# A change to a kernel

A Trainium2 kernel in Tile for eight cores. Each change is traced through the code before it is run; then its result is given, and at the end why.

## The inputs

From the reference program:

~~~python
kernel_name = 'mk_vit_tower_d1_tok_img1024_r4_9f3988'
~~~

The reference program's inputs, by name, type and shape, before any split over the cores:

~~~text
x: bfloat16 [4, 512, 256, 4]
L0_tok_weight: bfloat16 [256, 4]
L0_tok_weighted_sum: bfloat16 [256, 256]
L0_attn_W_qkv: bfloat16 [256, 768]
L0_attn_b_qkv: bfloat16 [768]
L0_attn_W_proj: bfloat16 [256, 256]
L0_attn_b_proj: bfloat16 [256]
L0_ffn_Wr: bfloat16 [256, 8]
L0_ffn_br: bfloat16 [8]
L0_ffn_W1: bfloat16 [8, 256, 1024]
L0_ffn_b1: bfloat16 [8, 1024]
L0_ffn_W2: bfloat16 [8, 1024, 256]
L0_ffn_b2: bfloat16 [8, 256]
~~~

## The kernel

This version passes the check below.

~~~python
import contextlib
import numpy as np
import ml_dtypes
from concourse import mybir
import concourse.bass as bass
from concourse.kernels.custom_comms import mesh
F = mybir.dt.float32
B = mybir.dt.bfloat16
I32 = mybir.dt.int32
AF = mybir.ActivationFunctionType
OP = mybir.AluOpType
AX = mybir.AxisListType
GROUPS = [list(range(8))]
BF = ml_dtypes.bfloat16
def input_shard_spec():
    return {"x": (("core_a", "core_b"), None, None, None)}
def _slopes():
    s = np.array([2.0 ** (-0.5 * (i + 1)) for i in range(16)], np.float32)
    return s.astype(BF).astype(np.float32)
def _constants():
    sl = _slopes()
    iloc = np.arange(256, dtype=np.float32)
    qc = np.zeros((2, 128, 4, 256), np.float32)
    kc = np.zeros((128, 4, 512), np.float32)
    for h in range(16):
        t, r = h // 4, 32 * (h % 4)
        for par in range(2):
            qc[par, r + 16, t, 128:] = sl[h]
            qc[par, r + 17, t, 128:] = -iloc[128:]
            qc[par, r + 18, t, :] = par * sl[h]
            qc[par, r + 19, t, :] = -iloc * par
        kc[r + 16, t, 0:128] = iloc[:128]
        kc[r + 17, t, 0:128] = sl[h]
        kc[r + 18, t, 256:] = iloc - 256
        kc[r + 19, t, 256:] = sl[h]
    p = np.arange(128)
    tri = np.minimum(p[None, :] - p[:, None], 0).astype(np.float32)
    slopes = np.array([2.0 ** (-0.5 * (i + 1)) for i in range(16)])
    decay = np.exp(slopes[None, :, None] * np.minimum(p[:, None, None] - p[None, None, :], 0)).astype(np.float32)
    eye = np.eye(128, dtype=np.float32)
    upper = (p[:, None] < p[None, :]).astype(np.float32)
    iota1 = np.broadcast_to(np.arange(1, 257, dtype=np.float32), (128, 256))
    misc = np.concatenate([eye, tri, upper, iota1], axis=1)
    pmask = np.zeros((8, 128, 8), np.float32)
    for r in range(8):
        pmask[r, :, :r] = 1.0
    return qc, kc, decay, misc, pmask
def kernel(tc, ins, outs):
    nc = tc.nc
    qc_np, kc_np, se_np, misc_np, pmask_np = _constants()
    qc_d = nc.inline_tensor(qc_np.astype(BF), name="c_qc")
    kc_d = nc.inline_tensor(kc_np.astype(BF), name="c_kc")
    se_d = nc.inline_tensor(se_np.astype(BF), name="c_se")
    misc_d = nc.inline_tensor(misc_np.astype(BF), name="c_misc")
    pmask_d = nc.inline_tensor(pmask_np, name="c_pmask")
    xin = ins["x"][:, :, :, :].rearrange("b t i d -> (b t) (i d)")
    with (
        tc.tile_pool(name="sb", bufs=1) as sb,
        tc.tile_pool(name="wk", bufs=2) as wk,
        nc.allow_non_contiguous_dma(reason="small bias vectors"),
        contextlib.ExitStack() as phase,
    ):
        pbig = phase.enter_context(tc.tile_pool(name="pbig", bufs=2, space=bass.MemoryType.PSUM))
        psm = phase.enter_context(tc.tile_pool(name="psm", bufs=2, space=bass.MemoryType.PSUM))
        pacc = phase.enter_context(tc.tile_pool(name="pacc", bufs=2, space=bass.MemoryType.PSUM))
        def big(shape, dt=F):
            return pbig.tile(shape, dt, name="big", tag="big")
        def sm(shape, dt=F):
            return psm.tile(shape, dt, name="sm", tag="sm")
        def acc(shape, dt=F):
            return pacc.tile(shape, dt, name="acc", tag="acc")
        ET = mybir.EngineType
        pid = nc.sync.partition_id()
        half = pid % 2
        identt = sb.tile([128, 128], B, name="identt")
        wsb = sb.tile([128, 2, 256], B, name="wsb")
        wsm = sb.tile([128, 2, 4], B, name="wsm")
        xs = [sb.tile([128, 2, 1024], B, name=f"x{hf}") for hf in range(2)]
        wqkv = sb.tile([128, 2, 768], B, name="wqkv")
        qc = sb.tile([128, 4, 256], B, name="qc")
        kc = sb.tile([128, 4, 512], B, name="kc")
        decay = sb.tile([128, 16, 128], B, name="decay")
        misc = sb.tile([128, 640], B, name="misc")
        bv = sb.tile([128, 2], B, name="bv")
        wproj = sb.tile([128, 2, 256], B, name="wproj")
        bproj = sb.tile([1, 256], B, name="bproj")
        bpc = sb.tile([128, 2], B, name="bpc")
        br = sb.tile([128, 8], B, name="br")
        wr = sb.tile([128, 2, 8], B, name="wr")
        pmask = sb.tile([128, 8], F, name="pmask")
        b1p = sb.tile([128, 1024], B, name="b1p")
        b2p = sb.tile([8, 256], B, name="b2p")
        w1 = [sb.tile([128, 2, 1024], B, name=f"w1_{e}") for e in range(8)]
        w2 = [sb.tile([128, 8, 256], B, name=f"w2_{e}") for e in range(8)]
        bqkv = ins["L0_attn_b_qkv"]
        junk = sb.tile([128, 512], B, name="junk")
        brow = sb.tile([1, 2, 16, 32], B, name="brow")
        quarter = sb.tile([1, 2], B, name="quarter")
        nc.vector.memset(junk[:], 0.0)
        nc.vector.memset(brow[:], 0.0)
        nc.vector.memset(quarter[:, 0:1], 0.25)
        nc.vector.memset(quarter[:, 1:2], 1.0)
        oT = sb.tile([128, 2, 768], B, name="oT")
        SW = sb.tile([128, 2, 768], B, name="SW")
        nc.vector.memset(b1p[:], 0.0)
        nc.vector.memset(SW[:], 0.0)
        wqk = sb.tile([128, 2, 2, 16, 32], B, name="wqk")
        nc.gpsimd.memset(wqk[:], 0.0)
        with tc.manual_schedule(engines={ET.SP}):
            nc.scalar.dma_start(out=identt[:], in_=misc_d[:, 0:128])
            nc.scalar.dma_start(out=wsb[:], in_=ins["L0_tok_weighted_sum"][:, :].rearrange("(b p) i -> p b i", p=128))
            nc.scalar.dma_start(out=wsm[:], in_=ins["L0_tok_weight"][:, :].rearrange("(b p) d -> p b d", p=128))
            for t in range(2):
                nc.sync.dma_start(out=xs[0][:, t, :], in_=xin[bass.ds(half * 256 + t * 128, 128), :])
            nc.sync.dma_start(out=xs[1][:], in_=xin[bass.ds((1 - half) * 256, 256), :].rearrange("(t p) f -> p t f", p=128))
            nc.scalar.dma_start(out=wqkv[:], in_=ins["L0_attn_W_qkv"][:, :].rearrange("(b p) f -> p b f", p=128))
            nc.sync.dma_start(out=qc[:], in_=qc_d[bass.ds(half, 1), :, :, :].rearrange("o p t q -> p (o t) q"))
            nc.scalar.dma_start(out=brow[:, :, :, 0:16], in_=bqkv[0:512].rearrange("(o w h d) -> o w h d", o=1, w=2, d=16))
            nc.sync.dma_start(out=kc[:], in_=kc_d[:, :, :])
            nc.sync.dma_start(out=bv[:], in_=bqkv[512:768].rearrange("(b p) -> p b", p=128))
            nc.sync.dma_start(out=decay[:], in_=se_d[:, :, :])
            nc.sync.dma_start(out=misc[:, 128:640], in_=misc_d[:, 128:640])
            nc.sync.dma_start(out=wproj[:], in_=ins["L0_attn_W_proj"][:, :].rearrange("(b p) f -> p b f", p=128))
            nc.sync.dma_start(out=bproj[:], in_=ins["L0_attn_b_proj"][:].rearrange("(o c) -> o c", o=1))
            nc.sync.dma_start(out=bpc[:], in_=ins["L0_attn_b_proj"][:].rearrange("(b p) -> p b", p=128))
            nc.sync.dma_start(out=br[:], in_=ins["L0_ffn_br"][:].partition_broadcast(128))
            nc.sync.dma_start(out=wr[:], in_=ins["L0_ffn_Wr"][:, :].rearrange("(b p) e -> p b e", p=128))
            nc.sync.dma_start(out=pmask[:], in_=pmask_d[bass.ds(pid, 1), :, :].rearrange("o p r -> (o p) r"))
            nc.sync.dma_start(out=b1p[0:8, :], in_=ins["L0_ffn_b1"][:, :])
            nc.sync.dma_start(out=b2p[:], in_=ins["L0_ffn_b2"][:, :])
            for e in range(8):
                nc.sync.dma_start(out=w1[e][:], in_=ins["L0_ffn_W1"][e, :, :].rearrange("(k p) h -> p k h", p=128))
                nc.sync.dma_start(out=w2[e][:], in_=ins["L0_ffn_W2"][e, :, :].rearrange("(k p) h -> p k h", p=128))
        ident = identt[:]
        upper = misc[:, 256:384]
        iota1 = misc[:, 384:640]
        dg = sb.tile([128, 2, 4, 128], B, name="dg")
        wsmf = sb.tile([128, 2, 4], F, name="wsmf")
        wt_hi = sb.tile([128, 2, 4, 256], B, name="wt_hi")
        va = sb.tile([128, 4, 16, 17], B, name="va")
        mhalf = sb.tile([128, 2], F, name="mhalf")
        bqkf = sb.tile([128, 2, 4], F, name="bqkf")
        hnT = sb.tile([128, 2, 512], B, name="hnT")
        hres = sb.tile([128, 2, 256], F, name="hres")
        qa = sb.tile([128, 4, 256], B, name="qa")
        ka = sb.tile([128, 4, 512], B, name="ka")
        wflat = wqk[:].rearrange("p c w h d -> p c w (h d)")
        wbb = sb.tile([128, 2, 128], B, name="wbb")
        ones = sb.tile([128, 128], B, name="ones")
        avg = sb.tile([128, 128], B, name="avg")
        wrc = sb.tile([128, 2, 8], F, name="wrc")
        wrs = sb.tile([128, 2, 2, 8], B, name="wrs")
        wpT = sb.tile([128, 2, 256], B, name="wpT")
        wpr = sb.tile([128, 2, 8], F, name="wpr")
        wprs = sb.tile([128, 2, 2, 8], B, name="wprs")
        wts_ = sb.tile([128, 2, 2, 4, 8], B, name="wts_")
        wtr = sb.tile([128, 2, 4, 8], F, name="wtr")
        wtrs = sb.tile([128, 2, 2, 4, 8], B, name="wtrs")
        lres = sb.tile([128, 2, 8], F, name="lres")
        def token_weights(ib, ob, ps):
            nc.tensor.matmul(ps, wsb[:, ob, ib * 128:(ib + 1) * 128], dg[:, ob], start=True, stop=True)
            return wt_hi[:, ib, :, ob * 128:(ob + 1) * 128]
        xT = {}
        def turn_x(hf, t, copy):
            xp = (sm if hf == 0 else acc)([128, 8, 128], B)
            for ib in range(2):
                for d in range(4):
                    src = xs[hf][:, t, :].rearrange("p (b i d) -> p b i d", b=2, d=4)[:, ib, :, d]
                    nc.tensor.transpose(xp[:, ib * 4 + d, :], src, ident)
            xT[hf, t] = sb.tile([128, 8, 128], B, name=f"xT{hf}{t}")
            copy(xT[hf, t][:], xp[:])
        hps, hns = {}, {}
        stat = {}
        def tokens(hf, t, pool, c0=0, c1=8):
            if c0 == 0:
                hps[hf, t] = pool([128, 256])
            hp = hps[hf, t]
            for c in range(c0, c1):
                nc.tensor.matmul(hp[:], xT[hf, t][:, c, :], wt_hi[:, c // 4, c % 4, :], start=(c == 0), stop=(c == 7), skip_group_check=True)
        def moments(hf, t):
            hp = hps[hf, t]
            st = wk.tile([128, 6], F, name="st")
            mv = wk.tile([128, 2], F, name="mv")
            rstd = wk.tile([128, 1], F, name="rstd")
            nc.vector.bn_stats(st[:], hp[:])
            nc.vector.bn_aggr(mv[:], st[:])
            nc.vector.tensor_scalar(rstd[:], mv[:, 1:2], 1e-5, None, op0=OP.add)
            nc.gpsimd.tensor_tensor(rstd[:], rstd[:], mhalf[:, 0:1], op=OP.pow)
            stat[hf, t] = mv, rstd
        def normal(hf, t):
            hp, (mv, rstd) = hps[hf, t], stat[hf, t]
            hn = wk.tile([128, 256], B, name="hn")
            nc.vector.tensor_scalar(hn[:], hp[:], mv[:, 0:1], rstd[:], op0=OP.subtract, op1=OP.mult)
            hns[hf, t] = hn
        def turn_h(hf, t):
            tp = (big if hf == 0 else sm)([128, 2, 128], B)
            for cb in range(2):
                nc.tensor.transpose(tp[:, cb, :], hns[hf, t][:, cb * 128:(cb + 1) * 128], ident)
            c0 = hf * 256 + t * 128
            nc.vector.tensor_copy(hnT[:, :, c0:c0 + 128], tp[:])
        def queries(t, pool=sm):
            ps = pool([128, 256])
            for cb in range(2):
                nc.tensor.matmul(ps[:], wflat[:, cb, 0, t * 128:(t + 1) * 128], hnT[:, cb, 0:256], start=(cb == 0), stop=(cb == 1))
            nc.vector.scalar_tensor_tensor(qa[:, t, :], ps[:], bqkf[:, 0, t:t + 1], qc[:, t, :], op0=OP.add, op1=OP.add)
        def keys(hf, t, pool=sm):
            ps = pool([128, 256])
            cs = slice(hf * 256, hf * 256 + 256)
            for cb in range(2):
                nc.tensor.matmul(ps[:], wflat[:, cb, 1, t * 128:(t + 1) * 128], hnT[:, cb, cs], start=(cb == 0), stop=(cb == 1))
            nc.vector.scalar_tensor_tensor(ka[:, t, cs], ps[:], bqkf[:, 1, t:t + 1], kc[:, t, cs], op0=OP.add, op1=OP.add)
        def values(hf):
            ps = sm([128, 2, 256])
            for t in range(2):
                for cb in range(2):
                    c0 = hf * 256 + t * 128
                    nc.tensor.matmul(ps[:, t, :], hnT[:, cb, c0:c0 + 128], wqkv[:, cb, 512:768], start=(cb == 0), stop=(cb == 1))
            nc.scalar.copy(va[:, hf * 2:hf * 2 + 2, :, 0:16], ps[:].rearrange("p t (h d) -> p t h d", d=16))
        pv, pw = [], []
        pts = {}
        def router_weights():
            ps = sm([128, 8])
            for cb in range(2):
                nc.tensor.matmul(ps[:], avg[:], wr[:, cb, :], start=(cb == 0), stop=(cb == 1))
            for cb in range(2):
                nc.vector.tensor_tensor(wrc[:, cb, :], wr[:, cb, :], ps[:], op=OP.subtract)
            nc.vector.tensor_copy(wrs[:, :, 0, :], wrc[:])
            nc.vector.tensor_tensor(wrs[:, :, 1, :], wrc[:], wrs[:, :, 0, :], op=OP.subtract)
            tp = sm([128, 2, 256], B)
            for a in range(2):
                for b in range(2):
                    nc.tensor.transpose(tp[:, b, a * 128:(a + 1) * 128], wproj[:, a, b * 128:(b + 1) * 128], ident)
            nc.vector.tensor_copy(wpT[:], tp[:])
        def router_fold():
            ps = sm([128, 2, 8])
            for a in range(2):
                for b in range(2):
                    for i in range(2):
                        nc.tensor.matmul(ps[:, a, :], wpT[:, b, a * 128:(a + 1) * 128], wrs[:, b, i, :], start=(b == 0 and i == 0), stop=(b == 1 and i == 1))
            nc.vector.tensor_copy(wpr[:], ps[:])
            nc.vector.tensor_copy(wprs[:, :, 0, :], wpr[:])
            nc.vector.tensor_tensor(wprs[:, :, 1, :], wpr[:], wprs[:, :, 0, :], op=OP.subtract)
        def output_bias():
            ps = sm([128, 256])
            for cb in range(2):
                nc.tensor.matmul(ps[:], bv[:, cb:cb + 1].to_broadcast([128, 128]), wproj[:, cb, :], start=(cb == 0), stop=False)
            nc.tensor.matmul(ps[:], ones[0:1, :], bproj[:], start=False, stop=True)
            nc.vector.tensor_copy(obias[:], ps[:])
        def residual_fold():
            wt = wk.tile([128, 2, 4, 8], F, name="wt")
            nc.vector.tensor_tensor(wt[:], wsm[:].unsqueeze(3).to_broadcast([128, 2, 4, 8]), wrc[:].unsqueeze(2).to_broadcast([128, 2, 4, 8]), op=OP.mult)
            nc.vector.tensor_copy(wts_[:, :, 0], wt[:])
            nc.vector.tensor_tensor(wts_[:, :, 1], wt[:], wts_[:, :, 0], op=OP.subtract)
        def residual_fold2():
            ps = sm([128, 2, 4, 8])
            for ib in range(2):
                for ob in range(2):
                    for i in range(2):
                        nc.tensor.matmul(ps[:, ib], wsb[:, ob, ib * 128:(ib + 1) * 128], wts_[:, ob, i], start=(ob == 0 and i == 0), stop=(ob == 1 and i == 1))
            nc.vector.tensor_copy(wtr[:], ps[:])
            nc.vector.tensor_copy(wtrs[:, 0], wtr[:])
            nc.vector.tensor_tensor(wtrs[:, 1], wtr[:], wtrs[:, 0], op=OP.subtract)
        def residual_logits():
            ps = big([128, 2, 8])
            for q in range(2):
                for c in range(8):
                    for i in range(2):
                        nc.tensor.matmul(ps[:, q, :], xT[0, q][:, c, :], wtrs[:, i, c // 4, c % 4, :], start=(c == 0 and i == 0), stop=False)
                for i in range(2):
                    for cb in range(2):
                        nc.tensor.matmul(ps[:, q, :], bv[:, cb:cb + 1].to_broadcast([128, 128]), wprs[:, cb, i, :], start=False, stop=False)
                        nc.tensor.matmul(ps[:, q, :], bpc[:, cb:cb + 1].to_broadcast([128, 128]), wrs[:, cb, i, :], start=False, stop=(i == 1 and cb == 1))
            nc.vector.tensor_copy(lres[:], ps[:])
        def stay(n):
            for i in range(n):
                nc.tensor.matmul(pw[i % 2][:, 272:512], junk[:, 0:128], junk[:, 0:240], start=False, stop=False, skip_group_check=True)
        def scores(hf, pair):
            t, g = pair // 2, (pair % 2) * 2
            pt = sb.tile([128, 2, 2, 256], B, name=f"pt{hf}{pair}", tag="pt", bufs=6)
            ps = big([128, 2, 2, 256])
            for k in range(2):
                for a in range(2):
                    r = 32 * (g + a)
                    nc.tensor.matmul(ps[:, a, k, :], ka[r:r + 32, t, (hf * 2 + k) * 128:(hf * 2 + k + 1) * 128], qa[r:r + 32, t, :], start=True, stop=True, tile_position=(r, 0))
            nc.scalar.activation(pt[:], ps[:], AF.Exp)
            pts[hf, pair] = pt
        def fade(pair):
                pt = pts[0, pair]
                dgl = pt[:].rearrange("p a k (s q) -> p a (k s) q", q=128)[:, :, 0::3, :]
                nc.gpsimd.tensor_tensor(dgl, dgl, decay[:, pair * 2:pair * 2 + 2, :].unsqueeze(2).to_broadcast([128, 2, 2, 128]), op=OP.mult)
        def weighted(hf, pair):
            pt = pts[hf, pair]
            for a in range(2):
                h = pair * 2 + a
                for q in range(2):
                    for k in range(2):
                        if len(pv) < 2:
                            pw.append(acc([128, 512]))
                            pv.append(pw[-1][:, 0:272].rearrange("p (h d) -> p h d", d=17))
                        nc.tensor.matmul(pv[q][:, h, :], pt[:, a, k, q * 128:(q + 1) * 128], va[:, hf * 2 + k, h, :], start=(hf == 0 and h == 0 and k == 0), stop=(hf == 1 and k == 1), skip_group_check=True)
        h2 = sb.tile([128, 2, 256], F, name="h2")
        xnb = sb.tile([128, 2, 256], B, name="xnb")
        st2 = sb.tile([128, 2, 6], F, name="st2")
        mv2 = sb.tile([128, 2, 2], F, name="mv2")
        rstd2 = sb.tile([128, 2], F, name="rstd2")
        lg = sb.tile([128, 2, 8], F, name="lg")
        lgc = sb.tile([128, 2, 8], F, name="lgc")
        rs = sb.tile([128, 2, 16], F, name="rs")
        y = sb.tile([128, 2, 256], B, name="y")
        yT = [sb.tile([128, 2, 128], B, name=f"yT{cb}") for cb in range(2)]
        obias = sb.tile([128, 256], F, name="obias")
        hhi = sb.tile([128, 2, 256], B, name="hhi")
        hlo = sb.tile([128, 2, 256], B, name="hlo")
        nmean = sb.tile([128, 2], F, name="nmean")
        nbias = sb.tile([128, 2], F, name="nbias")
        okm = sb.tile([128, 32], F, name="okm")
        okc = sb.tile([128, 1], F, name="okc")
        okb = sb.tile([128, 1], B, name="okb")
        bad = sb.tile([1, 4], I32, name="bad")
        lp = pp = okp = None
        def split_residual():
            nc.gpsimd.tensor_tensor(hres[:], hres[:], obias[:].unsqueeze(1).to_broadcast([128, 2, 256]), op=OP.add)
            nc.gpsimd.tensor_copy(hhi[:], hres[:])
            nc.gpsimd.tensor_tensor(hlo[:], hres[:], hhi[:], op=OP.subtract)
        def normalise(h0, h1):
            for q in range(2):
                nc.vector.reciprocal(rs[:, q, h0:h1], pv[q][:, h0:h1, 16])
            for q in range(2):
                nc.vector.tensor_tensor(y[:, q, h0 * 16:h1 * 16].rearrange("p (h d) -> p h d", d=16), pv[q][:, h0:h1, 0:16], rs[:, q, h0:h1].unsqueeze(2).to_broadcast([128, h1 - h0, 16]), op=OP.mult)
        def turn_y(cb, copy):
            tp = big([128, 2, 128], B)
            for q in range(2):
                nc.tensor.transpose(tp[:, q, :], y[:, q, cb * 128:(cb + 1) * 128], ident)
            copy(yT[cb][:], tp[:])
        def carry():
            for q in range(2):
                for i, part in enumerate((hhi, hlo)):
                    nc.tensor.matmul(pp[:, q, :], ident, part[:, q, :], start=(q == 0 and i == 0), stop=False, skip_group_check=True)
        def project(cb):
            for q in range(2):
                nc.tensor.matmul(pp[:, q, :], yT[cb][:, q, :], wproj[:, cb, :], start=False, stop=(cb == 1), skip_group_check=True)
            for q in range(2):
                for i in range(2):
                    nc.tensor.matmul(lp[:, q, :], yT[cb][:, q, :], wprs[:, cb, i, :], start=(cb == 0 and q == 0 and i == 0), stop=(cb == 1 and i == 1), skip_group_check=True)
        def check():
            nc.vector.tensor_scalar(okm[:], rs[:].rearrange("p q h -> p (q h)"), 1e-15, None, op0=OP.is_ge)
            nc.vector.scalar_tensor_tensor(okm[:], rs[:].rearrange("p q h -> p (q h)"), 1e15, okm[:], op0=OP.is_le, op1=OP.mult, accum_out=okc[:])
            nc.vector.tensor_copy(okb[:], okc[:])
            nc.tensor.matmul(okp, ones[:], okb[:], start=False, stop=True, skip_group_check=True)
            nc.vector.tensor_scalar(bad[:, 0:1], lp[0:1, 2, 0:1], 4095.5, None, op0=OP.is_lt)
        def moments2(late):
            for q in range(2):
                nc.vector.bn_stats(st2[:, q, :], pp[:, q, :])
            if late:
                residual_logits()
            nc.scalar.copy(h2[:], pp[:])
            for q in range(2):
                nc.vector.bn_aggr(mv2[:, q, :], st2[:, q, :])
            nc.vector.tensor_scalar(rstd2[:], mv2[:, :, 1], 1e-5, None, op0=OP.add)
            nc.vector.tensor_tensor(lgc[:], lp[:, 0:2, :], lres[:], op=OP.add)
            nc.vector.tensor_scalar(nmean[:], mv2[:, :, 0], -1.0, None, op0=OP.mult)
            nc.gpsimd.tensor_tensor(rstd2[:], rstd2[:], mhalf[:, 0:2], op=OP.pow)
        def spin(n, pool=big):
            wu = pool([128, 512])
            for i in range(n):
                nc.tensor.matmul(wu[:, 0:128], junk[:, 0:128], junk[:, 0:128], start=True, stop=True)
        def halves(out, in_):
            nc.scalar.copy(out[:, 0:4, :], in_[:, 0:4, :])
            nc.vector.tensor_copy(out[:, 4:8, :], in_[:, 4:8, :])
        with tc.manual_schedule(engines={ET.PE, ET.DVE, ET.Activation, ET.Pool}):
            wu = big([128, 512])
            for i in range(9):
                nc.tensor.matmul(wu[:], junk[:, 0:128], junk[:], start=True, stop=True)
            nc.gpsimd.memset(mhalf[:], -0.5)
            nc.vector.tensor_copy(wsmf[:], wsm[:])
            for ob in range(2):
                for d in range(4):
                    if ob == 1 and d >= 2:
                        nc.gpsimd.tensor_scalar(dg[:, ob, d, :], ident, wsmf[:, ob, d:d + 1], 0.0, op0=OP.mult, op1=OP.add)
                    else:
                        nc.vector.tensor_scalar(dg[:, ob, d, :], ident, wsmf[:, ob, d:d + 1], None, op0=OP.mult)
            for ob in range(2):
                for ib in range(2):
                    ps = (big, acc)[ob]([128, 512])
                    hi = token_weights(ib, ob, ps[:])
                    (nc.scalar.copy if ib == 0 else nc.vector.tensor_copy)(hi, ps[:])
            turn_x(0, 0, halves)
            turn_x(0, 1, halves)
            spin(6)
            nc.gpsimd.memset(va[:, :, :, 16:17], 1.0)
            for cb in range(2):
                nc.gpsimd.tensor_scalar(wqk[:, cb, 0, :, 0:16], wqkv[:, cb, 0:256].rearrange("p (h d) -> p h d", d=16), 0.25, 0.0, op0=OP.mult, op1=OP.add)
                nc.gpsimd.tensor_copy(wqk[:, cb, 1, :, 0:16], wqkv[:, cb, 256:512].rearrange("p (h d) -> p h d", d=16))
            nc.gpsimd.memset(ones[:], 1.0)
            nc.gpsimd.memset(oT[:], 0.0)
            tokens(0, 0, sm)
            moments(0, 0)
            tokens(0, 1, sm)
            moments(0, 1)
            turn_x(1, 0, nc.scalar.copy)
            bp = big([128, 2, 4])
            for w_ in range(2):
                for t in range(4):
                    nc.tensor.matmul(bp[:, w_, t:t + 1], brow[:, w_, t * 4:(t + 1) * 4, :], quarter[:, w_:w_ + 1], start=True, stop=True)
            nc.scalar.copy(bqkf[:], bp[:])
            turn_x(1, 1, nc.scalar.copy)
            normal(0, 0)
            normal(0, 1)
            for t in range(2):
                nc.scalar.copy(hres[:, t, :], hps[0, t][:])
            nc.gpsimd.memset(avg[:], 1.0 / 256.0)
            nc.gpsimd.memset(wbb[:], 0.0)
            turn_h(0, 0)
            tokens(1, 0, acc)
            turn_h(0, 1)
            tokens(1, 1, acc, 0, 4)
            queries(0)
            keys(0, 0)
            tokens(1, 1, acc, 4, 8)
            scores(0, 0)
            scores(0, 1)
            moments(1, 0)
            queries(1)
            keys(0, 1)
            moments(1, 1)
            queries(2)
            scores(0, 2)
            fade(0)
            keys(0, 2)
            normal(1, 0)
            scores(0, 3)
            fade(1)
            values(0)
            normal(1, 1)
            turn_h(1, 0)
            queries(3)
            scores(0, 4)
            fade(2)
            keys(0, 3)
            turn_h(1, 1)
            scores(0, 5)
            fade(3)
            weighted(0, 0)
            keys(1, 0)
            scores(0, 6)
            fade(4)
            weighted(0, 1)
            keys(1, 1)
            scores(0, 7)
            fade(5)
            weighted(0, 2)
            values(1)
            scores(1, 0)
            fade(6)
            weighted(0, 3)
            keys(1, 2)
            scores(1, 1)
            fade(7)
            weighted(0, 4)
            output_bias()
            keys(1, 3)
            scores(1, 2)
            weighted(0, 5)
            split_residual()
            router_weights()
            residual_fold()
            scores(1, 3)
            weighted(0, 6)
            weighted(1, 0)
            scores(1, 4)
            weighted(0, 7)
            weighted(1, 1)
            router_fold()
            scores(1, 5)
            weighted(1, 2)
            residual_fold2()
            scores(1, 6)
            weighted(1, 3)
            scores(1, 7)
            weighted(1, 4)
            weighted(1, 5)
            normalise(0, 8)
            pp = sm([128, 2, 256])
            carry()
            weighted(1, 6)
            weighted(1, 7)
            normalise(8, 16)
            turn_y(0, nc.scalar.copy)
            turn_y(1, nc.vector.tensor_copy)
            lp = sm([128, 3, 8])
            okp = lp[:, 2, 0:1]
            project(0)
            project(1)
            check()
            moments2(True)
            spin(8)
        def exact_attention():
            tri = sb.tile([128, 4, 128], F, name="tri", tag="ptf", bufs=1)
            for hh in range(4):
                nc.vector.tensor_scalar(tri[:, hh, :], misc[:, 128:256], 2.0 ** (-0.5 * (hh + 1)), None, op0=OP.mult)
            qt = sb.tile([128, 256], B, name="qt", tag="pt", bufs=6)
            kt = sb.tile([128, 512], B, name="kt", tag="pt", bufs=6)
            with tc.For_i(0, 4, 1) as t:
                nc.vector.tensor_copy(qt[:], qa[:, bass.ds(t, 1), :].rearrange("p o q -> p (o q)"))
                nc.vector.tensor_copy(kt[:], ka[:, bass.ds(t, 1), :].rearrange("p o k -> p (o k)"))
                for hh in range(4):
                    r = 32 * hh
                    for q in range(2):
                        ps = big([128, 512])
                        nc.tensor.matmul(ps[:], qt[r:r + 32, q * 128:(q + 1) * 128], kt[r:r + 32, :], start=True, stop=True, tile_position=(r, 0))
                        dia = ps[:, q * 128:(q + 1) * 128]
                        nc.vector.tensor_tensor(dia, dia, tri[:, hh, :], op=OP.add)
                        mx = wk.tile([128, 1], F, name="mx")
                        nc.vector.reduce_max(mx[:], ps[:], axis=AX.X)
                        nc.vector.tensor_scalar(mx[:], mx[:], -1.0, None, op0=OP.mult)
                        pe = sb.tile([128, 512], B, name="pe", tag="pt", bufs=6)
                        nc.scalar.activation(pe[:], ps[:], AF.Exp, bias=mx[:])
                        tp = big([128, 4, 128], B)
                        for k in range(4):
                            nc.tensor.transpose(tp[:, k, :], pe[:, k * 128:(k + 1) * 128], ident)
                        pq = sb.tile([128, 4, 128], B, name="pq", tag="pt", bufs=6)
                        nc.vector.tensor_copy(pq[:], tp[:])
                        for k in range(4):
                            nc.tensor.matmul(pv[q][:, bass.ds(t * 4 + hh, 1), :], pq[:, k, :], va[:, k, bass.ds(t * 4 + hh, 1), :], start=(k == 0), stop=(k == 3))
                nc.vector.tensor_scalar(tri[:], tri[:], 0.25, None, op0=OP.mult)
        flag = nc.values_load(bad[0:1, 0:1], min_val=0, max_val=1, skip_runtime_bounds_check_because="a comparison gives 0 or 1")
        with tc.If(flag > 0):
            exact_attention()
            carry()
            normalise(0, 16)
            for cb in range(2):
                turn_y(cb, nc.vector.tensor_copy)
                project(cb)
            moments2(False)
        top = sb.tile([128, 2, 8], F, name="top")
        ntop = sb.tile([128, 2], F, name="ntop")
        ex = sb.tile([128, 2, 8], F, name="ex")
        sel = sb.tile([128, 2, 8], B, name="sel")
        wts = sb.tile([128, 2, 8], F, name="wts")
        wsum = sb.tile([128, 2], F, name="wsum")
        rank1 = sb.tile([128, 2, 8], F, name="rank1")
        cnt = sb.tile([128, 8], F, name="cnt")
        cnti = sb.tile([1, 8], I32, name="cnti")
        offi = sb.tile([1, 8], I32, name="offi")
        scan = sb.tile([1, 8], F, name="scan")
        zero8 = sb.tile([1, 8], F, name="zero8")
        nc.gpsimd.memset(zero8[:], 0.0)
        warm = sb.tile([1, 1], F, name="warm")
        with tc.manual_schedule(engines={ET.PE, ET.DVE, ET.Activation}):
            nc.vector.tensor_tensor(nbias[:], nmean[:], rstd2[:], op=OP.mult)
            nc.scalar.activation(xnb[:, 0, :], h2[:, 0, :], AF.Identity, bias=nbias[:, 0:1], scale=rstd2[:, 0:1])
            for q in range(2):
                nc.vector.scalar_tensor_tensor(lg[:, q, :], lgc[:, q, :], rstd2[:, q:q + 1], br[:], op0=OP.mult, op1=OP.add)
            for q in range(2):
                nc.vector.max(top[:, q, :], lg[:, q, :])
            for q in range(2):
                nc.vector.tensor_scalar(sel[:, q, :], lg[:, q, :], top[:, q, 1:2], None, op0=OP.is_ge)
            spin(10)
            rk = sm([128, 3, 8])
            nc.tensor.matmul(rk[:, 2, :], ones[:], sel[:, 0, :], start=True, stop=False)
            nc.tensor.matmul(rk[:, 2, :], ones[:], sel[:, 1, :], start=False, stop=True)
            nc.tensor.matmul(rk[:, 0, :], upper, sel[:, 0, :], start=True, stop=True)
            nc.tensor.matmul(rk[:, 1, :], ones[:], sel[:, 0, :], start=True, stop=False)
            nc.tensor.matmul(rk[:, 1, :], upper, sel[:, 1, :], start=False, stop=True)
            spin(6)
            nc.vector.tensor_scalar(ntop[:], top[:, :, 0], -1.0, None, op0=OP.mult)
            nc.vector.tensor_scalar(xnb[:, 1, :], h2[:, 1, :], mv2[:, 1, 0:1], rstd2[:, 1:2], op0=OP.subtract, op1=OP.mult)
            for q in range(2):
                nc.scalar.activation(ex[:, q, :], lg[:, q, :], AF.Exp, bias=ntop[:, q:q + 1])
            nc.scalar.activation(warm[:], ex[0:1, 1, 0:1], AF.Gelu)
            nc.vector.tensor_scalar(cnti[:], rk[0:1, 2, :], 1.0, None, op0=OP.max)
            nc.vector.tensor_copy(cnt[:], rk[:, 2, :])
            nc.vector.scalar_tensor_tensor(rank1[:], rk[:, 0:2, :], 1.0, sel[:], op0=OP.add, op1=OP.mult)
        cnt_all = sb.tile([128, 8, 8], F, name="cnt_all")
        mesh.tile_mesh_allgather_device(tc, cnt_all[:], cnt[:], "R p f -> S p R f", replica_groups=GROUPS)
        phase.close()
        pm = phase.enter_context(tc.tile_pool(name="pm", bufs=1, space=bass.MemoryType.PSUM, reuse_waits="tile"))
        pn = [nc.tensor.shape_register(e) for e in range(16)]
        an = [nc.scalar.shape_register(e) for e in range(8)]
        dn = [nc.vector.shape_register(e) for e in range(8)]
        vals = {}
        def load_counts(et):
            _, vals[et] = nc.values_load_multi_w_load_instructions(cnti[0:1, :], engines=[et], min_val=1, max_val=256, skip_runtime_bounds_check_because="counts of 256 tokens, raised to at least 1")
        def set_shapes(eng, regs, et, e0, step):
            v = vals[et][e0 % 8:e0 % 8 + 4]
            eng.move_shape(regs[e0:e0 + 4], [[(1, n), (step, 2)] if step else [(int(e0 < 8), n)] for n in v])
        def offsets():
            yield nc.vector.tensor_tensor_scan(scan[:], cnt[0:1, :], zero8[:], 0.0, op0=OP.add, op1=OP.add)
            yield nc.vector.tensor_tensor(scan[:], scan[:], cnt[0:1, :], op=OP.subtract)
            yield nc.vector.tensor_scalar(offi[:], scan[:], 512.0, None, op0=OP.min)
        offs = {}
        def load_offsets(et):
            _, offs[et] = nc.values_load_multi_w_load_instructions(offi[0:1, :], engines=[et], min_val=0, max_val=512, skip_runtime_bounds_check_because="lowered to at most 512")
        wb = sb.tile([128, 2, 128], F, name="wb")
        S = sb.tile([128, 8, 2, 256], B, name="S")
        ST = sb.tile([128, 8, 128], B, name="ST")
        osb = sb.tile([128, 4, 256], B, name="osb")
        ots = [sb.tile([128, 2, 256], B, name=f"ots{i}") for i in range(2)]
        for i in range(2):
            nc.gpsimd.memset(ots[i][:], 0.0)
        xgs = [sb.tile([128, 2, 256], B, name=f"xgs{i}") for i in range(2)]
        gT = [sb.tile([128, 8, 256], B, name=f"gT{i}") for i in range(2)]
        def select(e):
            for t in range(2):
                nc.vector.tensor_scalar(S[:, e, t, :], iota1, rank1[:, t, e:e + 1], None, op0=OP.is_equal)
        def weigh(e, eng, et):
            for t in range(2):
                if eng is nc.gpsimd:
                    eng.tensor_scalar(SW[:, t, bass.ds(offs[et][e], 256)], S[:, e, t, :], wb[:, t, e:e + 1], 0.0, op0=OP.mult, op1=OP.add)
                else:
                    eng.tensor_scalar(SW[:, t, bass.ds(offs[et][e], 256)], S[:, e, t, :], wb[:, t, e:e + 1], None, op0=OP.mult)
        tmp = sb.tile([128, 8, 8], F, name="tmp")
        base = sb.tile([128, 8], F, name="base")
        gr = sb.tile([128, 2, 8], F, name="gr")
        def gates():
            for q in range(2):
                yield nc.vector.scalar_tensor_tensor(wts[:, q, :], ex[:, q, :], 1.0, sel[:, q, :], op0=OP.mult, op1=OP.mult, accum_out=wsum[:, q:q + 1])
            yield nc.vector.reciprocal(wsum[:], wsum[:])
            yield nc.vector.tensor_tensor(wts[:], wts[:], wsum[:].unsqueeze(2).to_broadcast([128, 2, 8]), op=OP.mult)
        def keep():
            yield nc.vector.tensor_tensor(tmp[:], cnt_all[:].rearrange("p r e -> p e r"), pmask[:].unsqueeze(1).to_broadcast([128, 8, 8]), op=OP.mult)
            yield nc.vector.reduce_sum(base[:], tmp[:], axis=AX.X)
            yield nc.vector.tensor_tensor(gr[:], rank1[:], base[:].unsqueeze(1).to_broadcast([128, 2, 8]), op=OP.add)
            yield nc.vector.scalar_tensor_tensor(wb[:, :, 0:8], gr[:], 512.0, wts[:], op0=OP.is_le, op1=OP.mult)
        fin = pm.tile([128, 2, 256], F, name="fin")
        state = {}
        def gather(e):
            xg = pm.tile([128, 2, 256], F, name="xg", tag="xg", bufs=1)
            for cb in range(2):
                for t in range(2):
                    nc.tensor.matmul(xg[:, cb, :].shape_from_register(pn[e]), xnb[:, t, cb * 128:(cb + 1) * 128], S[:, e, t, :].shape_from_register(pn[e]), start=(t == 0), stop=(t == 1))
            nc.vector.tensor_copy(xgs[e % 2][:].shape_from_register(dn[e]), xg[:].shape_from_register(dn[e]))
        def first(e):
            for u in range(4):
                hp = pm.tile([128, 2, 256], F, name="hp", tag="hp", bufs=4)
                for k in range(2):
                    hb = u * 2 + k
                    o = hp[:, k, :].shape_from_register(pn[e])
                    nc.tensor.matmul(o, b1p[:, hb * 128:(hb + 1) * 128], ident[:, e:e + 1].to_broadcast([128, 256]).shape_from_register(pn[8 + e]), start=True, stop=False)
                    for cb in range(2):
                        nc.tensor.matmul(o, w1[e][:, cb, hb * 128:(hb + 1) * 128], xgs[e % 2][:, cb, :].shape_from_register(pn[e]), start=False, stop=(cb == 1))
                nc.scalar.activation(gT[e % 2][:, u * 2:(u + 1) * 2, :].shape_from_register(an[e]), hp[:].shape_from_register(an[e]), AF.Gelu)
        def second(e):
            op_ = pm.tile([128, 2, 256], F, name="op", tag="op", bufs=2)
            for cb in range(2):
                for hb in range(8):
                    nc.tensor.matmul(op_[:, cb, :].shape_from_register(pn[e]), w2[e][:, hb, cb * 128:(cb + 1) * 128], gT[e % 2][:, hb, :].shape_from_register(pn[e]), start=(hb == 0), stop=(hb == 7))
            nc.vector.tensor_copy(ots[e % 2][:].shape_from_register(dn[e]), op_[:].shape_from_register(dn[e]))
        def place(e):
            nc.vector.tensor_copy(oT[:, :, bass.ds(offs[ET.DVE][e], 256)], ots[e % 2][:])
        wTp = sb.tile([128, 2, 128], B, name="wTp")
        with tc.manual_schedule(engines={ET.PE, ET.DVE, ET.Activation, ET.Pool}):
            load_counts(ET.PE)
            set_shapes(nc.tensor, pn, ET.PE, 0, 0)
            set_shapes(nc.tensor, pn, ET.PE, 8, 0)
            load_counts(ET.Activation)
            set_shapes(nc.scalar, an, ET.Activation, 0, 256)
            set_shapes(nc.scalar, an, ET.Activation, 4, 256)
            off_, gate_, keep_ = offsets(), gates(), keep()
            select(0)
            load_counts(ET.DVE)
            set_shapes(nc.vector, dn, ET.DVE, 0, 256)
            gather(0)
            select(1)
            set_shapes(nc.tensor, pn, ET.PE, 4, 0)
            set_shapes(nc.tensor, pn, ET.PE, 12, 0)
            next(off_)
            next(gate_)
            first(0)
            select(2)
            next(off_)
            gather(1)
            next(gate_)
            next(off_)
            next(gate_)
            select(3)
            gather(2)
            next(gate_)
            load_offsets(ET.Pool)
            set_shapes(nc.vector, dn, ET.DVE, 4, 256)
            load_offsets(ET.DVE)
            next(keep_)
            for i in range(1, 9):
                if i < 8:
                    first(i)
                if i < 6:
                    gather(i + 2)
                if i == 1:
                    next(keep_)
                if 1 <= i < 5:
                    select(i + 3)
                if i == 1:
                    next(keep_)
                if i == 8:
                    sp = pm.tile([128, 8, 128], B, name="xg", tag="xg", bufs=1)
                    for j in range(8):
                        nc.tensor.transpose(sp[:, j, :], SW[:, j % 2, (j // 2) * 128:(j // 2 + 1) * 128], ident)
                    nc.scalar.copy(ST[:], sp[:])
                if i == 1:
                    next(keep_)
                    nc.gpsimd.tensor_copy(wbb[:, :, 0:8], wb[:, :, 0:8])
                if 1 <= i < 5:
                    for e in range(0 if i == 1 else i + 3, i + 4):
                        weigh(e, nc.gpsimd, ET.Pool)
                second(i - 1)
                place(i - 1)
                if i == 6:
                    tp = pm.tile([128, 2, 128], B, name="xg", tag="xg", bufs=1)
                    for t in range(2):
                        nc.tensor.transpose(tp[:, t, :], wbb[:, t, :], ident)
                    nc.scalar.copy(wTp[:], tp[:])
                if i == 7:
                    for t in range(2):
                        nc.tensor.matmul(fin[:, t, :], wTp[0:8, t, :], b2p[:], start=(t == 0), stop=False, skip_group_check=True)
            for h in range(2):
                tr = pm.tile([128, 2, 256], B, name="hp", tag="hp", bufs=4)
                for j in range(4):
                    b = h * 2 + j // 2
                    nc.tensor.transpose(tr[:, j // 2, (j % 2) * 128:(j % 2 + 1) * 128], oT[:, j % 2, b * 128:(b + 1) * 128], ident)
                (nc.vector.tensor_copy, nc.scalar.copy)[h](osb[:, h * 2:h * 2 + 2, :], tr[:])
            res = sb.tile([128, 2, 256], B, name="res")
            for t in range(2):
                for b in range(4):
                    nc.tensor.matmul(fin[:, t, :], ST[:, b * 2 + t, :], osb[:, b, :], start=False, stop=(b == 3), skip_group_check=True)
                nc.vector.tensor_tensor(res[:, t, :], fin[:, t, :], h2[:, t, :], op=OP.add)
        every = sb.tile([128, 8, 512], B, name="every")
        mesh.tile_mesh_allgather_device(tc, every[:], res[:].rearrange("p t c -> p (t c)"), "R p f -> S p R f", replica_groups=GROUPS)
        nc.sync.dma_start(
            out=outs[0][:, :, :].rearrange("b t c -> (b t) c").rearrange("(r t p) c -> p (r t) c", t=2, p=128),
            in_=every[:].rearrange("p r (t c) -> p (r t) c", t=2),
        )
~~~

## The check

Each version is built for the chip and then run in the instruction-level simulator with its race detector on. The run must end, and the outputs must be finite and agree with the reference within bounds. A version can fail by a data race, a semaphore race, a deadlock, NaN or inf, wrong values, a read of memory that it has not written, or a refusal by the build. The simulator fills memory that was never written with NaN and refuses most reads of bytes that still belong to an earlier tile. Tile gives a tile its slot at its first write; tiles of one tag take their slots in the order in which the code first writes them, while other ready work may be reordered; a deadlock over slots is found when the kernel is built.

## Change 1, to the kernel above

~~~diff
--- before.py
+++ after.py
@@ -274,30 +274,29 @@
         def stay(n):
             for i in range(n):
                 nc.tensor.matmul(pw[i % 2][:, 272:512], junk[:, 0:128], junk[:, 0:240], start=False, stop=False, skip_group_check=True)
-        def scores(hf, pair):
-            t, g = pair // 2, (pair % 2) * 2
-            pt = sb.tile([128, 2, 2, 256], B, name=f"pt{hf}{pair}", tag="pt", bufs=6)
-            ps = big([128, 2, 2, 256])
-            for k in range(2):
-                for a in range(2):
-                    r = 32 * (g + a)
-                    nc.tensor.matmul(ps[:, a, k, :], ka[r:r + 32, t, (hf * 2 + k) * 128:(hf * 2 + k + 1) * 128], qa[r:r + 32, t, :], start=True, stop=True, tile_position=(r, 0))
+        def scores(hf, u):
+            t, k = u // 2, u % 2
+            pt = sb.tile([128, 4, 256], B, name=f"pt{hf}{u}", tag="pt", bufs=6)
+            ps = big([128, 4, 256])
+            for a in (0, 2, 1, 3):
+                r = 32 * a
+                nc.tensor.matmul(ps[:, a, :], ka[r:r + 32, t, (hf * 2 + k) * 128:(hf * 2 + k + 1) * 128], qa[r:r + 32, t, :], start=True, stop=True, tile_position=(r, 0))
             nc.scalar.activation(pt[:], ps[:], AF.Exp)
-            pts[hf, pair] = pt
-        def fade(pair):
-                pt = pts[0, pair]
-                dgl = pt[:].rearrange("p a k (s q) -> p a (k s) q", q=128)[:, :, 0::3, :]
-                nc.gpsimd.tensor_tensor(dgl, dgl, decay[:, pair * 2:pair * 2 + 2, :].unsqueeze(2).to_broadcast([128, 2, 2, 128]), op=OP.mult)
-        def weighted(hf, pair):
-            pt = pts[hf, pair]
-            for a in range(2):
-                h = pair * 2 + a
+            pts[hf, u] = pt
+        def fade(u):
+            t, k = u // 2, u % 2
+            dgl = pts[0, u][:, :, k * 128:(k + 1) * 128]
+            nc.gpsimd.tensor_tensor(dgl, dgl, decay[:, t * 4:t * 4 + 4, :], op=OP.mult)
+        def weighted(hf, u):
+            t, k = u // 2, u % 2
+            pt = pts[hf, u]
+            for a in range(4):
+                h = t * 4 + a
                 for q in range(2):
-                    for k in range(2):
-                        if len(pv) < 2:
-                            pw.append(acc([128, 512]))
-                            pv.append(pw[-1][:, 0:272].rearrange("p (h d) -> p h d", d=17))
-                        nc.tensor.matmul(pv[q][:, h, :], pt[:, a, k, q * 128:(q + 1) * 128], va[:, hf * 2 + k, h, :], start=(hf == 0 and h == 0 and k == 0), stop=(hf == 1 and k == 1), skip_group_check=True)
+                    if len(pv) < 2:
+                        pw.append(acc([128, 512]))
+                        pv.append(pw[-1][:, 0:272].rearrange("p (h d) -> p h d", d=17))
+                    nc.tensor.matmul(pv[q][:, h, :], pt[:, a, q * 128:(q + 1) * 128], va[:, hf * 2 + k, h, :], start=(hf == 0 and h == 0 and k == 0), stop=(hf == 1 and k == 1), skip_group_check=True)
         h2 = sb.tile([128, 2, 256], F, name="h2")
         xnb = sb.tile([128, 2, 256], B, name="xnb")
         st2 = sb.tile([128, 2, 6], F, name="st2")
~~~

### Trace

1. Hunks, in order. The diff is one hunk with three functions.
 - `scores(hf, u)`: the unit changes from two heads by two key blocks to four heads by one key block. `pt` becomes `[128, 4, 256]` (tag "pt", bufs 6), and `ps` becomes `[128, 4, 256]` fp32 (tag "big", bufs 2). The matmul order is `(0, 2, 1, 3)`, with PE row tiles 0, 32, 64 and 96.
 - `fade(u)`: touches `pts[0, u]` and `decay`, on Pool.
 - `weighted(hf, u)`: touches `pv`, `pw`, `va` and the accumulation flags. The call sites are unchanged, with u from 0 to 7.

2. Sizes. Old `pt` was 2·2·256·2 = 2048 bytes per partition; the new one is 4·256·2 = 2048. Old `ps` was 4096 bytes, which is two banks; the new one is also 4096. Pool totals are unchanged: big 2·2 banks, sm 2 and acc 2, making 8. There is no space question.

3. Do the operands exist when `scores` runs? The index `t = u // 2` equals the old `pair // 2`, so every call needs the same `qa[:, t]` and `ka[:, t]`. `scores(0, 0)` and `scores(0, 1)` need t=0, written by `queries(0)` and `keys(0, 0)` just above them. `scores(0, 5)` needs t=2, from `queries(2)` and `keys(0, 2)`. `scores(1, 7)` needs t=3, from `keys(1, 3)`. The key columns `(hf * 2 + k) * 128` for k=0 or 1 lie inside the slice `hf * 256` to `hf * 256 + 256` written by `keys`. All sources are written first.

4. Is the fade on the right blocks? The old slice `[:, :, 0::3, :]` picked (k=0, s=0) and (k=1, s=1), the two diagonal blocks. The new `pts[0, u][:, :, k * 128:(k + 1) * 128]` picks query block k for key block k, over heads 4t to 4t+3.
 - u=0: queries 0..127 with `decay[:, 0:4]`.
 - u=3: t=1, k=1, queries 128..255 with `decay[:, 4:8]`.
 - u=7: `decay[:, 12:16]`.
 Both operands are `[128, 4, 128]` bf16 in SBUF, legal for Pool. The call list runs fade 0 to 7, each before its `weighted(0, u)`. The values agree with the old ones.

5. Do the accumulation flags survive? In `weighted(0, 0)`, a=0 and q=0 append the first `pw`, and the start flag is set because hf, h and k are all 0. q=1 appends the second, also with start set. Each `pv[q]` is in its own bank, and its start matmul is the first issued there, so it clears the whole bank's bits.
 - h=1..3 at u=0 have no start and overwrite where the bit is clear.
 - `weighted(0, 1)` has k=1 and adds to heads 0..3.
 - `weighted(0, 2)` has h=4..7 and k=0, finds clear bits and overwrites.
 - `weighted(1, 7)` adds the last block to heads 12..15.
 Each head gets four contributions per q: hf 0 and 1 by k 0 and 1. This is the first of the two idioms in the Trainium skill's PSUM page.

6. Is `normalise(0, 8)` now early? It reads heads 0..7. These are u=0..3, complete after `weighted(1, 3)`, and the call stands after `weighted(1, 5)`. `normalise(8, 16)` follows `weighted(1, 7)`. Both are late enough.

7. Could the slots of "pt" deadlock? `scores(0, 0)` to `scores(0, 5)` fill six slots. `weighted(0, 0)` precedes `scores(0, 6)`. Later, `weighted(0, 5)` precedes `scores(1, 3)`, and `weighted(0, 6)` and `weighted(1, 0)` precede `scores(1, 4)`. One unit is still allocated per score call and freed per weighted call, in the same sequence as before, so nothing waits in a cycle.

8. PSUM banks of the score matmuls, by hand. `ps[:, a, :]` starts at byte a·1024. So a=0 and a=1 lie in the tile's first 2 KiB bank, and a=2 and a=3 in its second. The row tile is r = 32·a. Issue sequence for u=0:
 - row tile 0 to bank 0
 - row tile 64 to bank 1
 - row tile 32 to bank 0
 - row tile 96 to bank 1
 The old code wrote `ps[:, a, k, :]` with a stride of 2048 bytes per a, so within a tile one bank had one row tile only; k=0 and k=1 there shared the same array rows.

9. Can the matmuls of row tiles 0 and 32 be in flight together? They use disjoint row groups with independent weights. The Trainium skill's TensorE page says matmuls on distinct row groups run concurrently with starts about 4 ns apart, while N=256 takes 256 columns to stream, over 100 ns warm. The row tile 64 matmul between them is also in a different row group, so it is not shown to hold the third back; it separates starts by a few nanoseconds, not by a full stream. In-order completion does not prevent overlap.

10. Does anything order them? Both are on PE, so Tile gives queue order only, and it says this is not enough across row tiles. No semaphore lies between the four matmuls; `nc.scalar.activation(pt[:], ps[:], AF.Exp)` waits only after them. The PSUM page states that different row tiles may not access the same bank at the same time, and that two such writes into one bank and quadrant raise a collision from 4 fp32 columns upward. Here there are 256 columns over all 128 output partitions, so every quadrant is shared. The order `(0, 2, 1, 3)` separates neighbours only: 0 against 1 and 2 against 3 remain unordered. The same occurs in all 16 units, for both values of hf.

11. Remaining place: the Exp reads two banks after all four writes, through a Tile dependency, and writes 4·256 elements in matching order. `exact_attention` still asks for tag "pt" tiles no larger than 2048 bytes and uses one big tile per head, so it is untouched.

12. Weighing. Indices, flags, slots and consumers close, and the arithmetic should be the same. The one open fault is that two row tiles write one bank with nothing but issue order between them, first met in `scores(0, 0)`. A detector that covers row tiles should report a PSUM bank conflict. The doubt is whether the simulator models that overlap; if it does not, the values are right and the version would pass. The forecast is a bank conflict.

Verdict before the run: it fails with a data race (chance of passing: 35 in 100).

### Result

The version failed with a data race.

~~~text
concourse.bass_interp.WorkerRaceCondition: Worker process crashed during simulation: 1 (exit code 1), 2 (exit code 1), 3 (exit code 1), 4 (exit code 1), 5 (exit code 1), 6 (exit code 1), 7 (exit code 1), 8 (exit code 1)
Worker 1 raised bass_rust.PsumBankConflict: PSUM bank conflict (core 0): PE WRITE(big_420) and the earlier PE WRITE(big_420) both use PSUM bank 0, partitions 0-31, and nothing orders them: the earlier instruction is PE instruction #200 and engine PE is only synchronized with PE instructions through #190. PSUM collision: two Tensor Engine matmuls from different row tiles (stationary operands at SBUF partitions 0 and 32, tiling mode 32x128) write the same PSUM bank quadrant (partitions 0-127 and 0-127) without ordering. The PE array runs different row tiles of one tiling mode concurrently; on tr [cut]
Prior Instruction I-421 :  PE Matmult out=[dt.float32@big_420_set:[[1024, 128], [1, 256]]] in=[dt.bfloat16@qa_207_set:[[1024, 32], [1, 256]], dt.bfloat16@ka_208_set:[[2048, 32], [1, 128]]] start_tensor_calc=True stop_tensor_calc=True tile_size=(32, 128) tile_position=(0, 0) ldweights=False  layer=timed_kernel
Current Instruction I-423 :  PE Matmult out=[dt.float32@big_420_set+256:[[1024, 128], [1, 256]]] in=[dt.bfloat16@qa_207_set+32768:[[1024, 32], [1, 256]], dt.bfloat16@ka_208_set+65536:[[2048, 32], [1, 128]]] start_tensor_calc=True stop_tensor_calc=True tile_size=(32, 128) tile_position=(32, 0) ldweights=False  layer=timed_kernel
Prior Instruction Traceback:
File "kernel.py", line 419, in kernel
scores(0, 0)
File "kernel.py", line 283, in scores
nc.tensor.matmul(ps[:, a, :], ka[r:r + 32, t, (hf * 2 + k) * 128:(hf * 2 + k + 1) * 128], qa[r:r + 32, t, :], start=True, stop=True, tile_position=(r, 0))
~~~

## Trying a fix

Step 10 found it. The prior instruction I-421, at `tile_position=(0, 0)`, and the current I-423, at `(32, 0)` and offset `+256`, are a=0 and a=1 of `scores(0, 0)`. Both write bank 0, and PE is synchronized only through #190, short of #200. Each row tile needs its own bank.

~~~diff
--- before.py
+++ after.py
@@ -278,9 +278,10 @@
             t, k = u // 2, u % 2
             pt = sb.tile([128, 4, 256], B, name=f"pt{hf}{u}", tag="pt", bufs=6)
-            ps = big([128, 4, 256])
-            for a in (0, 2, 1, 3):
-                r = 32 * a
-                nc.tensor.matmul(ps[:, a, :], ka[r:r + 32, t, (hf * 2 + k) * 128:(hf * 2 + k + 1) * 128], qa[r:r + 32, t, :], start=True, stop=True, tile_position=(r, 0))
-            nc.scalar.activation(pt[:], ps[:], AF.Exp)
+            for j in (0, 2):
+                ps = big([128, 2, 512])
+                for a in range(j, j + 2):
+                    r = 32 * a
+                    nc.tensor.matmul(ps[:, a - j, 0:256], ka[r:r + 32, t, (hf * 2 + k) * 128:(hf * 2 + k + 1) * 128], qa[r:r + 32, t, :], start=True, stop=True, tile_position=(r, 0))
+                nc.scalar.activation(pt[:, j:j + 2, :], ps[:, :, 0:256], AF.Exp)
             pts[hf, u] = pt
         def fade(u):
~~~

Each head now has a bank to itself: two `big` tiles of 4096 bytes per unit, one bank per row tile, so the total stays at 8 banks. Reuse of a slot waits for its Exp. The unused half of each bank is never read. The new risk is that a unit takes both `big` slots, but each is released by its own Exp before a later tile needs it. The indices and flags of `weighted` were already sound, so a pass is expected. Chance of passing: 90 in 100.

The patched version passed the check.

The run confirms that one bank per row tile removes the conflict, and that indices, slots and values agree in the simulator; it was not run on a chip. The patch cures the fault and keeps four heads by one key block. It gives up the single Exp per unit and half of each bank. One unit now takes both `big` slots, so the next unit's first matmuls wait for this unit's first Exp.

## Why change 1 failed

The deciding rule is in the Trainium skill's PSUM page: two row tiles may not write one bank and quadrant at the same time, and software has to keep them apart. Before the change the 512-fp32 step per `a` did so: k=0 and k=1 shared a bank, but also a row tile.

The hazard is real on a chip: the page reports error 1004 for such writes at 4 or more fp32 columns. This kernel itself was not run on a chip.

The trace in hindsight. The forecast was right, and by the real cause. Steps 8 to 10 decided it.

One side statement is false. Step 11 says `exact_attention` "uses one big tile per head". It asks for `ps` and `tp` for each of two `q`, which is four big tiles per head. The conclusion there does not depend on it.

Step 12 left open whether the simulator models the overlap; the run settles that its race detector reports the unordered pair. No step named a second fault, and the patched version, which keeps the new `fade` and `weighted`, showed none.

To carry over. When a change repacks row-tiled matmuls into a PSUM tile, compute each output's 2 KiB bank and 32-partition quadrants beside its `tile_position`, and check that no quadrant of a bank takes unordered writes from two row tiles of one tiling mode. Issuing other row tiles between them does not order them.
